# A change to a kernel

A Trainium2 kernel in raw Bass. Each change is traced through the code before it is run; then its result is given, and at the end why.

## The inputs

From the reference program:

~~~python
kernel_name = 'mk_macaron_d1_jaxref_r8_15e8fd'
_drawn_inputs = setup_inputs
def setup_inputs(seed: int=0):
    np.random.seed(seed)
    _w = jnp.asarray
    def _L0_attn_setup():
        import jax, jax.numpy as jnp
        import numpy as np
        D_MODEL = 128
        N_HEADS = 16
        WINDOW = 32
        SEQ = 512
        BATCH = 1
        NEG_INF = -1e+30
        key = jax.random.key(seed)
        ks = jax.random.split(key, 5)
        scale = 0.02
        inp = {'x': jax.random.normal(ks[0], (BATCH, SEQ, D_MODEL), jnp.float32)}
        for i, name in enumerate(['Wq', 'Wk', 'Wv', 'Wo']):
            inp[name] = jax.random.normal(ks[1 + i], (D_MODEL, D_MODEL), jnp.float32) * scale
        for name in ['bq', 'bk', 'bv', 'bo']:
            inp[name] = jnp.zeros((D_MODEL,), jnp.float32)
        return inp
    _L0_attn_in = _L0_attn_setup()
    def _L0_ffn_setup():
        import jax, jax.numpy as jnp
        import numpy as np
        D_MODEL = 128
        D_FF = 512
        NUM_EXPERTS = 8
        key = jax.random.key(seed)
        ks = jax.random.split(key, 8)
        scale_in = 1.0 / np.sqrt(D_MODEL)
        scale_ff = 1.0 / np.sqrt(D_FF)
        x = jax.random.normal(ks[0], (4, 256, D_MODEL), dtype=jnp.float32)
        gate_w = jax.random.uniform(ks[1], (NUM_EXPERTS, D_MODEL), jnp.float32, -scale_in, scale_in)
        gate_b = jax.random.uniform(ks[2], (NUM_EXPERTS,), jnp.float32, -scale_in, scale_in)
        expert_bias = jnp.zeros((NUM_EXPERTS,), dtype=jnp.float32)
        w1 = jax.random.uniform(ks[3], (NUM_EXPERTS, D_MODEL, D_FF), jnp.float32, -scale_in, scale_in)
        b1 = jax.random.uniform(ks[4], (NUM_EXPERTS, D_FF), jnp.float32, -scale_in, scale_in)
        w2 = jax.random.uniform(ks[5], (NUM_EXPERTS, D_FF, D_MODEL), jnp.float32, -scale_ff, scale_ff)
        b2 = jax.random.uniform(ks[6], (NUM_EXPERTS, D_MODEL), jnp.float32, -scale_ff, scale_ff)
        return {'x': x, 'gate_w': gate_w, 'gate_b': gate_b, 'expert_bias': expert_bias, 'w1': w1, 'b1': b1, 'w2': w2, 'b2': b2}
    _L0_ffn_in = _L0_ffn_setup()
    _d = {'L0_attn_x': _L0_attn_in['x'], 'L0_attn_Wq': _L0_attn_in['Wq'], 'L0_attn_bq': _L0_attn_in['bq'], 'L0_attn_Wk': _L0_attn_in['Wk'], 'L0_attn_bk': _L0_attn_in['bk'], 'L0_attn_Wv': _L0_attn_in['Wv'], 'L0_attn_bv': _L0_attn_in['bv'], 'L0_attn_Wo': _L0_attn_in['Wo'], 'L0_attn_bo': _L0_attn_in['bo'], 'L0_ffn_gate_w': _L0_ffn_in['gate_w'], 'L0_ffn_gate_b': _L0_ffn_in['gate_b'], 'L0_ffn_expert_bias': _L0_ffn_in['expert_bias'], 'L0_ffn_w1': _L0_ffn_in['w1'], 'L0_ffn_b1': _L0_ffn_in['b1'], 'L0_ffn_w2': _L0_ffn_in['w2'], 'L0_ffn_b2': _L0_ffn_in['b2']}
    _x0 = _d['L0_attn_x']
    _d['L0_attn_x'] = jax.random.normal(jax.random.fold_in(jax.random.key(seed), 1), (16, 256, 128), dtype=_x0.dtype)
    del _x0
    return _d
def setup_inputs(seed=0):
    import zlib
    import numpy as np
    out = dict(_drawn_inputs(seed))
    spreads = {'L0_attn_bq': (0.0, 0.8),
     'L0_attn_bk': (0.0, 0.8),
     'L0_attn_bv': (0.0, 0.301),
     'L0_attn_bo': (0.0, 0.1),
     'L0_ffn_expert_bias': (0.0, 0.1)}
    factors = {'L0_attn_Wq': 8.0, 'L0_attn_Wk': 8.0, 'L0_attn_Wv': 3.79}
    for name, (base, spread) in spreads.items():
        noise = np.random.default_rng([zlib.crc32(name.encode()), seed]).standard_normal(out[name].shape)
        drawn = base * np.exp(spread * noise) if base else spread * noise
        out[name] = jnp.asarray(drawn.astype(out[name].dtype))
    for name, factor in factors.items():
        out[name] = (out[name] * factor).astype(out[name].dtype)
    return out
~~~

## The kernel

This version passes the check below. Parts that the changes do not touch are left out, as marked.

~~~python
from contextlib import ExitStack
import numpy as np
import concourse.bass as bass
from concourse import mybir
F32 = mybir.dt.float32
BF16 = mybir.dt.bfloat16
I32 = mybir.dt.int32
ALU = mybir.AluOpType
ACT = mybir.ActivationFunctionType
AX = mybir.AxisListType
P = 128
BATCH, SEQ, D = 16, 256, 128
HEADS, HD, WINDOW = 16, 8, 32
EXPERTS, DFF = 8, 512
EPS = 1e-5
NEG = -1e30
TOKENS = BATCH * SEQ
TILES = TOKENS // P
HALF_TILES = TILES // 2
HALF_TOKENS = TOKENS // 2
GROUP = 4
GATES0 = TILES // GROUP
def gates(L, g):
    return g + 1 if L == 0 else GATES0 + 2 * g + 2
GROUPS = TILES // GROUP
FTILES = TILES + EXPERTS - 1
FIRST_TILES = -(-(HALF_TOKENS - EXPERTS * (P - 1)) // P)
FIRST_HALF = HALF_TILES + EXPERTS - 1
TABLE_TILE = 5
EBITS = 3
EDIGITS = 24 // EBITS
EWORDS = -(-FTILES // EDIGITS)
FC = DFF // P
QB = 32
NQB = SEQ // QB
G4 = HEADS // 4
KPAD = QB + SEQ
VW = QB + 4
SCALE = float(HD) ** -0.5
AHEAD = 4
REGION = TOKENS // P + 1
SPARE = EXPERTS * REGION
BLOCKS = SPARE + FTILES - TILES
SEGMENTS = 3 * EXPERTS
RING = 12
EBITS = 3
EDIGITS = 24 // EBITS
EWORDS = -(-FTILES // EDIGITS)
FC = DFF // P
QB = 32
NQB = SEQ // QB
G4 = HEADS // 4
KPAD = QB + SEQ
VW = QB + 4
SCALE = float(HD) ** -0.5
AHEAD = 4
CONSTS = {}
_at = 0
for _name, _n in (("ident", P), ("mask", 2 * QB), ("mask_first", 2 * QB), ("head_col", 4),
                  ("before", P), ("rank_down", EXPERTS), ("tile_steps", TILES), ("tile_ends", HALF_TILES),
# ... lines 61 to 66 left out
N_CONSTS = _at
def constants():
    c = np.zeros((P, N_CONSTS), np.float32)
    def put(name, a):
        at, n = CONSTS[name]
        c[:, at:at + n] = np.broadcast_to(a, (P, n))
# ... lines 73 to 94 left out
    put("segment_expert", np.tile(e, 3)[None, :])
    put("digit", np.tile(float(EXPERTS) ** np.arange(EDIGITS), EWORDS)[None, :])
    return c
ROW = D + 4
NO_TOKEN = TOKENS
def numbers():
    return (P * np.arange(TILES)[None, :] + np.arange(P)[:, None]).astype(np.int32)
def wait(eng, sem, value):
    if isinstance(value, int) and value <= 0:
        return
    eng.wait_ge(sem, value)
class Experts:
    def __init__(self, eng, name):
        self.eng = eng
        self.words = [eng.alloc_register(f"{name}_experts{w}") for w in range(EWORDS)]
    def load(self, table, w):
        self.eng.reg_load(self.words[w], table[0:1, w:w + 1])
    def of(self, J):
        j = J % FTILES
        e = (self.eng.snap(self.words[j // EDIGITS]) // EXPERTS ** (j % EDIGITS)) % EXPERTS
        return self.eng.snap(e, min_val=0, max_val=EXPERTS - 1)
class Chain:
    def __init__(self, eng, sem):
        self.eng, self.sem, self.k = eng, sem, 0
    def mark(self, ins):
        self.k += 1
        return ins.then_inc(self.sem, 1)
    def wait(self):
        self.eng.wait_ge(self.sem, self.k)
    def then(self, ins):
        self.mark(ins)
        self.wait()
def macaron(nc, x, Wq, bq, Wk, bk, Wv, bv, Wo, bo, gate_w, gate_b, expert_bias, w1, b1, w2, b2, consts, ids, out):
    with ExitStack() as ctx:
        def sb(name, shape, dt=F32):
            return ctx.enter_context(nc.sbuf_tensor(name, shape, dt))
        def sem(name):
            return ctx.enter_context(nc.semaphore(name))
        X = sb("X", [P, TILES, D])
        XN = sb("XN", [P, TILES, ROW])
        YG = sb("YG", [P, HALF_TILES, D])
# ... lines 136 to 139 left out
        WQ, WK, WV, WO = (sb(n, [P, D]) for n in ("WQ", "WK", "WV", "WO"))
        BQKV = sb("BQKV", [P, 3])
        BO = sb("BO", [P, D])
        GW = sb("GW", [P, EXPERTS])
        GB = sb("GB", [P, 2, EXPERTS])
        GBS = sb("GBS", [P, EXPERTS])
        C = sb("C", [P, N_CONSTS])
        def const(name):
            at, n = CONSTS[name]
            return C[:, at:at + n]
# ... lines 150 to 155 left out
        BQM = sb("BQM", [P, 4])
        GT = sb("GT", [P, 2, GROUP * D])
        L = sb("L", [P, TILES, EXPERTS])
# ... lines 159 to 202 left out
        IDS = sb("IDS", [P, TILES], I32)
        pads = sb("pads", [P, ROW])
        AN = sb("AN", [P, 2, 2, D])
        AT = sb("AT", [P, 2, SEQ])
        QH = sb("QH", [P, 2, NQB, 4 * QB])
        KS = sb("KS", [P, 2, KPAD])
        WVX = sb("WVX", [P, 4, 3, QB])
        VB = sb("VB", [P, 2, NQB * 2 * G4, VW])
        top = sb("top", [P, G4 * NQB])
        E = sb("E", [P, 2, G4 * NQB, QB])
        PT = sb("PT", [P, 2, G4 * NQB, QB])
        PU = sb("PU", [P, 2, G4 * NQB, QB])
        rden = sb("rden", [P, 2 * G4, 4])
        ON = sb("ON", [P, 2, D])
        OT = sb("OT", [P, SEQ])
        PS = ctx.enter_context(nc.psum_tensor("PS", [P, 8, 512], F32))
        BANK_ACT, BANK_DVE = 6, 7
        GATE_X_B, GATE_L_B = (BANK_ACT, 0), (BANK_DVE, 1)
        TURN_B, QK_B, V_B, O_B = 4, 5, 6, 7
        LOGITS_AT = 2 * G4 * VW
        RANK_AT, COUNT_AT = LOGITS_AT + 2 * EXPERTS, LOGITS_AT + 6 * EXPERTS
        RANK_B, COUNT_B = (2, 3), (5, 4)
        TABLE_AT = 2 * P
        TABLE_IN_O = COUNT_AT + EXPERTS
        XT_B, HA_B, HB_B, Y_B = (0, 1), (2, 3), (4, 5), (6, 7)
        xs_d = [nc.dram_tensor(f"sorted_x{L}", [BLOCKS * P, ROW], F32, kind="Internal").ap() for L in range(2)]
        y_d = nc.dram_tensor("y_by_token", [TOKENS, D], F32, kind="Internal").ap()
        x_d = x.rearrange("b s d -> (b s) d")
        out_d = out.rearrange("b s d -> (b s) d")
        x_loaded = [sem(f"x_loaded{g}") for g in range(GATES0)]
        w_gate = sem("w_gate_loaded")
        w_attention = sem("w_attention_loaded")
# ... lines 235 to 239 left out
        ids_loaded = sem("ids_loaded")
        y_back = [sem(f"y_back{q}") for q in range(GATES0)]
        x_mid = sem("x_after_ffn")
        out_stored = [sem(f"out_stored{h}") for h in range(2)]
        const_ready = sem("const_ready")
        const_half = sem("minus_half_ready")
        bufs_zeroed = sem("bufs_zeroed")
# ... lines 247 to 259 left out
        gl_full = sem("gl_full")
        gl_done = sem("gl_done")
# ... lines 262 to 304 left out
        N_GATE, N_ATTENTION = 5, 7
        block = ctx.enter_context(nc.Block())
        def done(J):
            return AHEAD + J + 1
        def slot_free(J):
            return AHEAD + J - 1
        def lap(J):
            return J // RING * 16
        def y_landed(eng, end):
            for s in range(RING):
                eng.wait_ge(y_scattered[s], 16 * len(range(s, end, RING)))
        @block.sync
        def _(sp):
            x_t = x_d.rearrange("(t p) d -> p t d", p=P)
            y_t = y_d.rearrange("(t p) d -> p t d", p=P)
            out_t = out_d.rearrange("(t p) d -> p t d", p=P)
            for G in range(GATES0):
                tiles = slice(G * GROUP, (G + 1) * GROUP)
                sp.dma_start(X[:, tiles, :], x_t[:, tiles, :]).then_inc(x_loaded[G], 16)
# ... lines 324 to 332 left out
            def store_pads(L):
                sp.wait_ge(pads_known, L + 1)
                for e in range(EXPERTS):
                    row = sp.value_load(pad_row[L][0:1, e:e + 1], min_val=0, max_val=(SPARE - 1) * P)
                    sp.dma_start(xs_d[L][bass.ds(row, P), :], pads[:]).then_inc(pads_stored[L], 16)
# ... lines 338 to 362 left out
            def store_x(b):
                sp.wait_ge(o_read, b + 1)
                sp.dma_start(out_t[:, 2 * b:2 * b + 2, :], X[:, 2 * b:2 * b + 2, :]
                             ).then_inc(out_stored[b * 2 // HALF_TILES], 16)
# ... lines 367 to 391 left out
        def _(pool):
# ... lines 393 to 397 left out
            pool.memset(eps[:], EPS)
            chain.then(pool.memset(minus_half[:], -0.5))
            pool.sem_inc(const_half, 1)
            pool.memset(VB[:], 0.0)
            pool.memset(KS[:], 0.0).then_inc(bufs_zeroed, 1)
            def scatter(L, tiles):
                pool.wait_ge(slots_ready, GROUPS * L + tiles[-1] // GROUP + 1)
                for t in tiles:
                    pool.indirect_dma_start(
                        out=xs_d[L], out_offset=bass.IndirectOffsetOnAxis(ap=slot[L][:, t:t + 1], axis=0),
                        in_=XN[:, t, :], in_offset=None).then_inc(scattered[L][t // HALF_TILES], 16)
            def add_y(J):
                L, j = divmod(J, FTILES)
                if L == 1 and j in (0, FIRST_TILES):
                    pool.wait_ge(out_stored[0 if j == 0 else 1], 16 * BATCH // 2)
                pool.wait_ge(y_ready, done(J))
                pool.indirect_dma_start(
                    out=out_d if L else y_d,
                    out_offset=bass.IndirectOffsetOnAxis(ap=xs[:, J % RING, D:D + 1].bitcast(I32), axis=0),
                    in_=ys[:, J % RING, :], in_offset=None, bounds_check=TOKENS - 1, oob_is_err=False,
                    compute_op=ALU.add if L else ALU.bypass).then_inc(y_scattered[J % RING], 16)
            def rsqrt(first, n):
                tiles = slice(first, first + n)
                chain.then(pool.tensor_tensor(var_eps[:, tiles], mv[:, tiles, 1], eps[:, tiles], ALU.add))
                return pool.tensor_tensor(rstd[:, tiles], var_eps[:, tiles], minus_half[:, tiles], ALU.pow)
            def gate_rsqrt(G, n):
                pool.wait_ge(gate_mv_ready, G + n)
                rsqrt(G * GROUP, n * GROUP).then_inc(gate_rstd_ready, n)
            def normalised(dst, b, k):
                pool.sem_inc(pool_waits, 1)
                chain.then(pool.tensor_tensor(dst, x_of(b), mv[:, k:k + 2, 0:1].broadcast_to([P, 2, D]), ALU.subtract))
                return pool.tensor_tensor(dst, dst, rstd[:, k:k + 2].unsqueeze(2).broadcast_to([P, 2, D]), ALU.mult)
            def x_of(b):
                return X[:, b * 2:b * 2 + 2, :]
            def mask_previous(b, s):
                pool.wait_ge(pt_ready, b + 1)
                wait(pool, pv_full, b - 1)
                pool.tensor_tensor(PU[:, s], PT[:, s], const("previous").unsqueeze(1).broadcast_to([P, G4 * NQB, QB]),
                                   ALU.mult).then_inc(pu_ready, 1)
            def step(b, s, have):
                p = (b - 7) // 2
                if 0 <= p < BATCH // 2:
                    first = p * GROUP + (b + 1) % 2 * 2
                    pool.wait_ge(gn_ready, GATES0 + 2 * p + 2)
                    scatter(1, range(first, first + 2))
                if have(-1):
                    mask_previous(b - 1, 1 - s)
                if have(3) or have(-3):
                    o = 1 - s
                    pool.wait_ge(mv_ready, b - FIRST_STEP)
                    chain.then(rsqrt(4 * o, 4))
                    if have(-3):
                        normalised(XN[:, 2 * b - 6:2 * b - 4, 0:D], b - 3, 4 * o + 2).then_inc(gn_ready, 1)
                    if have(3):
                        wait(pool, at_full, b + 2)
                        normalised(AN[:, o], b + 3, 4 * o).then_inc(an_ready, 1)
            for G in range(4):
                gate_rsqrt(G, 1)
            scatter(0, range(0, 4))
            gate_rsqrt(4, 4)
            for g in range(1, GROUPS):
                scatter(0, range(g * GROUP, (g + 1) * GROUP))
            pool.wait_ge(w_attention, 16 * N_ATTENTION)
            pool.wait_ge(const_ready, 1)
            wv = WV[:].rearrange("p (g r j) -> p r g j", r=4, j=HD)
            for t, sign in enumerate((-1.0, 1.0, 1.0)):
                for r in range(4):
                    pool.tensor_scalar(WVX[:, r, t, :].rearrange("p (g j) -> p g j", j=HD), wv[:, r], sign, None, ALU.mult)
            chain.then(pool.tensor_copy(VB[:, :, :, QB:VW].rearrange("p s m h -> p (s m) h"),
                                        const("quarter_col").unsqueeze(1).broadcast_to([P, 2 * NQB * 2 * G4, 4])))
            pool.sem_inc(weights_turned, 1)
            for h in range(2):
                pool.wait_ge(scattered[0][h], 16 * HALF_TILES)
            for j in range(FTILES):
                for b, at in AHEAD_STEPS:
                    if j == at + 1:
                        straight_step(step, b)
                add_y(j)
            attention_schedule(step, AHEAD_STEPS[-1][0] + 1)
            for b in range(3):
                straight_step(step, LAST_STEP + b)
            for J in range(FTILES, 2 * FTILES):
                add_y(J)
        @block.scalar
        def _(act):
            def setup(*loads):
                for dst, src in loads:
                    act.dma_start(dst, src).then_inc(w_gate, 16)
            setup((C[:], consts), (GW[:], gate_w))
            act.wait_ge(const_half, 1)
            nc.scalar.activation(warm[:], minus_half[:, 0:1], ACT.Identity)
            setup((GB[:, 0, :], gate_b.partition_broadcast(P)), (GB[:, 1, :], expert_bias.partition_broadcast(P)),
                  (BQKV[:, 0:1], bq.rearrange("(p o) -> p o", o=1)))
            act.dma_start(IDS[:], ids).then_inc(ids_loaded, 16)
            e = Experts(act, "act")
            for c in (xt_ready, w2_ready, ha_ready, gt_ready):
                act.sem_inc(c, AHEAD)
            def gate_norm(G):
                act.wait_ge(gate_scale_ready, G + 1)
                for tile in range(G * GROUP, (G + 1) * GROUP):
                    last = nc.scalar.activation(XN[:, tile, 0:D], X[:, tile, :], ACT.Identity,
                                                bias=minus_mean_rstd[:, tile:tile + 1], scale=rstd[:, tile:tile + 1])
                last.then_inc(gn_ready, 1)
            def gate_turned(G, s, n, bank):
                act.wait_ge(gx_full, G + 1)
                act.wait_ge(gl_full, AHEAD + G - 1)
                nc.scalar.copy(GT[:, s, 0:n * D], PS[:, bank, 0:n * D]).then_inc(gt_ready, 1)
            def ffn(L):
                first, end = L * FTILES, (L + 1) * FTILES
                def xte(J):
                    act.wait_ge(xt_full, done(J))
                    act.wait_ge(hb_full, slot_free(J))
                    nc.scalar.copy(xT[:, J % 2, :], PS[:, XT_B[J % 2], 0:P]).then_inc(xt_ready, 1)
                def relu(J):
                    s, expert = J % 2, e.of(J)
                    act.wait_ge(ha_full, done(J))
                    for c in range(FC // 2):
                        last = nc.scalar.activation(hT[:, s, c, :], PS[:, HA_B[s], c * P:(c + 1) * P], ACT.Relu,
                                                    bias=B1[:, bass.ds(expert, 1), c])
                    last.then_inc(ha_ready, 1)
# ... lines 518 to 529 left out
                relu(first)
                for J in range(first, end):
                    j = J + 1 - first
                    if j == FIRST_TILES:
                        act.wait_ge(route_ready, 2 * L + 2)
                    if j == FIRST_TILES or j % EDIGITS == 0 and FIRST_TILES < j < FTILES:
                        e.load(experts_of[2 * L + 1], j // EDIGITS)
                    if J + 2 < end:
                        xte(J + 2)
                    if J + 1 < end:
                        relu(J + 1)
                        place_w2(J + 1)
                act.sem_inc(act_phase, 1)
            def at_copy(b, s):
                act.wait_ge(at_full, b + 1)
                wait(act, v_full, b - 1)
                nc.scalar.copy(AT[:, s, :], PS[:, TURN_B, 0:SEQ]).then_inc(at_ready, 1)
            def qk_copy(b, s):
                act.wait_ge(qk_full, b + 1)
                wait(act, s_full, b - 1)
                for h in range(4):
                    nc.scalar.activation(QH[:, s, :, h * QB:(h + 1) * QB],
                                         PS[:, QK_B, 0:SEQ].rearrange("p (k q) -> p k q", q=QB), ACT.Identity,
                                         bias=BQM[:, h:h + 1], scale=const("head_col")[:, h:h + 1])
                nc.scalar.activation(KS[:, s, QB:KPAD], PS[:, QK_B, SEQ:2 * SEQ], ACT.Identity,
                                     bias=BQKV[:, 1:2]).then_inc(qk_ready, 1)
            def copy_previous(b, s):
                act.wait_ge(s_full, b + 1)
                wait(act, pt_ready, b - 1)
                nc.scalar.copy(E[:, s], PS[:, 0:G4, :].rearrange("p g (m w k) -> p (g m) w k", w=2, k=QB)[:, :, 0, :]
                               ).then_inc(s_half, 1)
            def exp(b, s):
                act.wait_ge(s_ready, b + 1)
                e2 = E[:, s].rearrange("p m k -> p (m k)")
                nc.scalar.activation(e2, e2, ACT.Exp, scale=SCALE).then_inc(e_ready, 1)
            def gate_copy(b, s, beside):
                act.wait_ge(gx_full, GATES0 + b + 1)
                if beside:
                    act.wait_ge(ot_full, b + 3)
                act.wait_ge(gl_full, AHEAD + GATES0 + b - 1)
                nc.scalar.copy(GT[:, s, 0:2 * D], PS[:, TURN_B, SEQ:2 * SEQ]).then_inc(gt_ready, 1)
            def ot_bias(b):
                act.wait_ge(ot_full, b + 1)
                wait(act, o_full, b)
                nc.scalar.activation(OT[:], PS[:, TURN_B, 0:SEQ], ACT.Identity, bias=BQKV[:, 2:3]).then_inc(ot_ready, 1)
            def values(b, s):
                act.wait_ge(v_full, b + 1)
                wait(act, pv_full, b - 1)
                for r in range(4):
                    rows = slice(32 * r, 32 * r + 32)
                    last = nc.scalar.copy(VB[rows, s, :, r * HD:(r + 1) * HD],
                                          PS[rows, V_B, :].rearrange("p (m j) -> p m j", j=HD))
                last.then_inc(v_ready, 1)
            def step(b, s, have):
                if have(2):
                    at_copy(b + 2, s)
                if have(0):
                    values(b, s)
                if have(1):
                    copy_previous(b + 1, 1 - s)
                if have(0):
                    exp(b, s)
                if have(2):
                    qk_copy(b + 2, s)
                if have(-3):
                    gate_copy(b - 3, 1 - s, have(-1))
                if have(-1):
                    ot_bias(b - 1)
            for h in range(2):
                first, end = 4 * h, 4 * h + 4
                gate_norm(first)
                gate_norm(first + 1)
                for G in range(first, end):
                    gate_turned(G, G % 2, GROUP, GATE_X_B[G % 2])
                    if G + 2 < end:
                        gate_norm(G + 2)
            act.wait_ge(w_ffn, 64)
            nc.scalar.mul(B2[:], B2[:], 0.5).then_inc(b2_halved, 1)
            act.sem_inc(act_phase, 1)
            ffn(0)
            act.wait_ge(w_attention, 16 * N_ATTENTION)
            act.wait_ge(weights_turned, 1)
            act.wait_ge(bufs_zeroed, 1)
            attention_schedule(step)
            act.sem_inc(act_phase, 1)
            ffn(1)
        @block.vector
        def _(dve):
            chain = Chain(dve, dve_step)
            e = Experts(dve, "dve")
            for c in (w1_ready, hb_ready, y_ready, gl_done):
                dve.sem_inc(c, AHEAD)
            def prepare_constants():
                def repeated(name, n):
                    return const(name).unsqueeze(1).broadcast_to([P, n, 2 * QB])
                def blocks(mask, at, n):
                    return mask[:, at * 2 * QB:(at + n) * 2 * QB].rearrange("p (m k) -> p m k", k=2 * QB)
                dve.wait_ge(w_gate, 16 * N_GATE)
                nc.vector.tensor_copy(repeated_b[:], const("repeated"))
                nc.vector.tensor_copy(before_b[:], const("before"))
                nc.vector.tensor_copy(region_b[:], const("region"))
                nc.vector.tensor_tensor(GBS[:], GB[:, 0, :], GB[:, 1, :], ALU.add)
                nc.vector.tensor_copy(blocks(mask_b, 0, 1), repeated("mask_first", 1))
                nc.vector.tensor_copy(blocks(mask_b, 1, NQB - 1), repeated("mask", NQB - 1))
                nc.vector.tensor_scalar(BQM[:], const("head_col"), BQKV[:, 0:1], None,
                                        ALU.mult).then_inc(const_ready, 1)
            def statistics(k, n):
                dve.sem_inc(norm_waits, 1)
                for t in range(k, k + n):
                    last = nc.vector.bn_aggr(mv[:, t, :], stats[:, t, :])
                return last
            def tile_statistics(tile, k):
                return nc.vector.bn_stats(stats[:, k, :], X[:, bass.ds(tile, 1), :].rearrange("p o d -> p (o d)"))
            def group_statistics(G):
                dve.wait_ge(x_loaded[G], 16)
                for tile in range(G * GROUP, (G + 1) * GROUP):
                    last = nc.vector.bn_stats(stats[:, tile, :], X[:, tile, :])
                chain.then(last)
                statistics(G * GROUP, GROUP).then_inc(gate_mv_ready, 1)
            def gate_scale(G, n):
                dve.wait_ge(gate_rstd_ready, G + n)
                tiles = slice(G * GROUP, (G + n) * GROUP)
                nc.vector.scalar_tensor_tensor(out=minus_mean_rstd[:, tiles], in0=mv[:, tiles, 0], scalar=-1.0,
                                               in1=rstd[:, tiles], op0=ALU.mult, op1=ALU.mult
                                               ).then_inc(gate_scale_ready, n)
            def gate_logits(G, tile, n, bank, at=2 * D):
                dve.wait_ge(gl_full, AHEAD + G + 1)
                nc.vector.tensor_tensor(
                    L[:, bass.ds(tile, n), :], PS[:, bank, at:at + n * EXPERTS].rearrange("p (t e) -> p t e", t=n),
                    GBS[:].unsqueeze(1).broadcast_to([P, n, EXPERTS]), ALU.add).then_inc(gl_done, 1)
            routing = Chain(dve, route_step)
            group_shape = [P, GROUP, EXPERTS]
            def route_top(L, g):
                dve.wait_ge(gl_done, AHEAD + gates(L, g))
                routing.mark(nc.vector.tensor_reduce(r_max[:], L_of(g), AX.X, ALU.max))
            def L_of(g):
                return L[:, g * GROUP:(g + 1) * GROUP, :]
            def route_tied(g):
                routing.wait()
                routing.mark(nc.vector.tensor_tensor(r_a[:], L_of(g), r_max[:].unsqueeze(2).broadcast_to(group_shape),
                                                     ALU.is_ge))
            def route_order():
                routing.wait()
                routing.mark(nc.vector.tensor_tensor(
                    r_b[:], r_a[:], const("rank_down").unsqueeze(1).broadcast_to(group_shape), ALU.mult))
            def route_first():
                routing.wait()
                routing.mark(nc.vector.tensor_reduce(r_top[:], r_b[:], AX.X, ALU.max))
# ... lines 678 to 682 left out
            def route_choice(L, g):
                route_top(L, g)
                route_tied(g)
                route_order()
                route_first()
                route_onehot(g)
            def route_own(L, g, bank, at):
                dve.wait_ge(rank_full, GROUPS * L + g + 1)
                return routing.mark(nc.vector.tensor_tensor(
                    r_c[:], PS[:, bank, at:at + GROUP * EXPERTS].rearrange("p (t e) -> p t e", e=EXPERTS),
                    onehot[:, g * GROUP:(g + 1) * GROUP, :], ALU.mult))
            def route_slot(L, g):
                routing.wait()
                nc.vector.tensor_reduce(slot[L][:, g * GROUP:(g + 1) * GROUP], r_c[:], AX.X, ALU.max
                                        ).then_inc(slots_ready, 1)
            def read_half(L, bank, at):
                dve.wait_ge(counted, 2 * L + 1)
                chain.mark(nc.vector.tensor_copy(r_half[:], PS[:, bank, at:at + EXPERTS]))
            def half_tiles():
                shape = [P, EXPERTS, HALF_TILES]
                chain.wait()
                counts = r_half[:].unsqueeze(2).broadcast_to(shape)
                nc.vector.tensor_copy(seg_block[:, 0], const("region"))
                chain.mark(nc.vector.tensor_tensor(
                    r_full[:], counts, const("tile_ends").unsqueeze(1).broadcast_to(shape), ALU.is_ge))
                chain.then(nc.vector.tensor_tensor(
                    r_steps[:, :, 0:HALF_TILES], counts,
                    const("tile_steps")[:, 0:HALF_TILES].unsqueeze(1).broadcast_to(shape), ALU.is_gt))
                nc.vector.tensor_reduce(r_tiles[:, 0], r_steps[:, :, 0:HALF_TILES], AX.X, ALU.add)
                chain.then(nc.vector.tensor_reduce(seg_n[:, 0], r_full[:], AX.X, ALU.add))
                nc.vector.tensor_tensor(seg_n[:, 1], r_tiles[:, 0], seg_n[:, 0], ALU.subtract)
                nc.vector.tensor_tensor(seg_block[:, 1], seg_n[:, 0], const("region"), ALU.add)
                chain.mark(nc.vector.tensor_tensor(seg_block[:, 2], r_tiles[:, 0], const("region"), ALU.add))
            def read_all(L, bank, at):
                dve.wait_ge(counted, 2 * L + 2)
                chain.mark(nc.vector.tensor_copy(r_all[:], PS[:, bank, at:at + EXPERTS]))
# ... lines 719 to 727 left out
            def segment_ends(n):
                chain.wait()
                shape = [P, n, EXPERTS, EXPERTS]
                earlier = const("earlier_expert").rearrange("p (e f) -> p e f", e=EXPERTS)
                chain.then(nc.vector.tensor_tensor(
                    seg_pre[:, 0:n], seg_n[:, 0:n].unsqueeze(2).broadcast_to(shape),
                    earlier.unsqueeze(1).broadcast_to(shape), ALU.mult))
                chain.mark(nc.vector.tensor_reduce(seg_end[:, 0:n], seg_pre[:, 0:n], AX.X, ALU.add))
                for k in range(1, n):
                    chain.wait()
                    chain.mark(nc.vector.tensor_scalar(seg_end[:, k], seg_end[:, k],
                                                       seg_end[:, k - 1, EXPERTS - 1:EXPERTS], None, ALU.add))
            def segment_of_tile(n):
                m = n * EXPERTS
                ends, counts, blocks = (a[:].rearrange("p k e -> p (k e)")[:, 0:m] for a in (seg_end, seg_n, seg_block))
                chain.wait()
                nc.vector.tensor_scalar(seg_over[:, 0:m], ends, const("tile_number"), None, ALU.is_le)
                chain.then(nc.vector.tensor_tensor(seg_first[:, 0:m], ends, counts, ALU.subtract))
                nc.vector.tensor_scalar(seg_begun[:, 0:m], seg_first[:, 0:m], const("tile_number"), None, ALU.is_le)
                nc.vector.tensor_tensor(seg_step[:, 0:m], blocks, seg_first[:, 0:m], ALU.subtract)
                chain.then(nc.vector.tensor_scalar(seg_base[:], seg_over[:, m - 1:m], float(SPARE - TILES),
                                                   const("tile_number"), ALU.mult, ALU.add))
                chain.then(nc.vector.tensor_tensor(seg_in[:, 0:m], seg_begun[:, 0:m], seg_over[:, 0:m], ALU.subtract))
                nc.vector.tensor_tensor(seg_own[:, 0, 0:m], seg_in[:, 0:m], seg_step[:, 0:m], ALU.mult)
                chain.mark(nc.vector.tensor_tensor(seg_own[:, 1, 0:m], seg_in[:, 0:m],
                                                   const("segment_expert")[:, 0:m], ALU.mult))
            def tile_table(n):
                chain.wait()
                chain.then(nc.vector.tensor_reduce(seg_sum[:], seg_own[:, :, 0:n * EXPERTS], AX.X, ALU.add))
                nc.vector.tensor_copy(table[:, 1:2], seg_sum[:, 1:2])
                chain.then(nc.vector.tensor_tensor(table[:, 0:1], seg_sum[:, 0:1], seg_base[:], ALU.add))
                dve.sem_inc(table_full, 1)
            def read_table(k, bank, at):
                dve.wait_ge(table_turned, k + 1)
                n = EWORDS * EDIGITS
                nc.vector.tensor_copy(block_of[k][0:1, :], PS[0:1, bank, at:at + n])
                chain.mark(nc.vector.tensor_tensor(
                    r_digits[0:1].rearrange("p w k -> p (w k)"), PS[0:1, bank, at + n:at + 2 * n],
                    const("digit")[0:1, :], ALU.mult))
            def expert_words(k):
                chain.wait()
                chain.then(nc.vector.tensor_reduce(r_words[0:1], r_digits[0:1], AX.X, ALU.add))
                chain.then(nc.vector.tensor_copy(experts_of[k][0:1, :], r_words[0:1]))
                dve.sem_inc(route_ready, 1)
            def place_w1(J):
                expert = e.of(J)
                nc.vector.tensor_copy(w1s[:, J % 2, :], W1[:, bass.ds(expert, 1), :].rearrange("p o f -> p (o f)")
                                      ).then_inc(w1_ready, 1)
# ... lines 776 to 781 left out
            def ffn(L, meanwhile):
                first, end = L * FTILES, (L + 1) * FTILES
                def relu(J):
                    s, expert = J % 2, e.of(J)
# ... lines 786 to 801 left out
                relu(first)
                for J in range(first, end):
                    meanwhile(J - first)
                    j = J + 2 - first
                    if j == FIRST_TILES or j % EDIGITS == 0 and FIRST_TILES < j < FTILES:
                        e.load(experts_of[2 * L + 1], j // EDIGITS)
                    if J + 2 < end:
                        place_w1(J + 2)
                    if J + 1 < end:
                        relu(J + 1)
                    add_b2(J)
# ... lines 813 to 818 left out
            def pack(b, s):
                sc = PS[:, 0:G4, :].rearrange("p g (m w k) -> p (g m) w k", w=2, k=QB)
                dve.wait_ge(s_half, b + 1)
                nc.vector.tensor_tensor(E[:, s], E[:, s], sc[:, :, 1, :], ALU.max).then_inc(s_read, 1)
            def row_max(b, s):
                dve.wait_ge(s_read, b + 1)
                dve.sem_inc(norm_waits, 1)
                chain.mark(nc.vector.tensor_reduce(top[:], E[:, s], AX.X, ALU.max))
            def subtract_max(b, s):
                chain.wait()
                nc.vector.tensor_tensor(E[:, s], E[:, s], top[:].unsqueeze(2).broadcast_to([P, G4 * NQB, QB]),
                                        ALU.subtract).then_inc(s_ready, 1)
            def turn(b, s):
                dve.wait_ge(e_ready, b + 1)
                wait(dve, pv_full, b - 1)
                nc.vector.transpose(PT[:, s], E[:, s]).then_inc(pt_ready, 1)
# ... lines 835 to 848 left out
            def step(b, s, have):
                if have(0):
                    pack(b, s)
                    row_max(b, s)
                slots = (b - 6) // 2 if b % 2 == 0 and 0 <= b - 6 else None
                choice = (b - 5) // 2 if b % 2 and 0 <= b - 5 else None
                if have(-4):
                    dve.wait_ge(gl_full, AHEAD + GATES0 + b - 3)
                if have(-2):
                    residual(b - 2)
# ... lines 859 to 864 left out
                if have(-4):
                    gate_logits(GATES0 + b - 4, (b - 4) * 2, 2, O_B, LOGITS_AT)
                if have(4):
                    add_ffn(b + 4)
                if slots is not None:
                    route_slot(1, slots)
                if choice is not None:
                    route_top(1, choice)
                if have(0):
                    subtract_max(b, s)
                if choice is not None:
                    route_tied(choice)
                if have(4):
                    dve.wait_ge(x_mid, b + 5)
                    dve.sem_inc(norm_waits, 1)
                    for t in range(2):
                        last = tile_statistics((b + 4) * 2 + t, 4 * s + t)
                if choice is not None:
                    route_order()
                if have(-2):
                    dve.wait_ge(o_read, b - 1)
                    dve.sem_inc(norm_waits, 1)
                    for t in range(2):
                        last = tile_statistics((b - 2) * 2 + t, 4 * s + 2 + t)
                if choice is not None:
                    route_first()
                if have(4) or have(-2):
                    chain.then(last)
                    wait(dve, an_ready, min(b + 3, BATCH))
                    if have(-4):
                        dve.wait_ge(gn_ready, GATES0 + b - 3)
                    first, end = 0 if have(4) else 2, 4 if have(-2) else 2
                    statistics(4 * s + first, end - first).then_inc(mv_ready, 1)
                if choice is not None:
                    route_onehot(choice)
                if have(-1):
                    normalise(b - 1)
                if have(0):
                    turn(b, s)
                if b == COUNT_STEP:
                    half_tiles()
                    segment_ends(1)
                if b == COUNT_STEP + 1:
                    segment_of_tile(1)
                    tile_table(1)
                if b == COUNT_STEP + 2:
                    expert_words(2)
            group_statistics(0)
            group_statistics(1)
            gate_scale(0, 1)
            group_statistics(2)
            gate_scale(1, 1)
            group_statistics(3)
            gate_scale(2, 1)
            prepare_constants()
            gate_scale(3, 1)
            dve.wait_ge(ids_loaded, 16)
            nc.vector.tensor_copy(XN[:, :, D:D + 1].bitcast(I32), IDS[:].unsqueeze(2))
            nc.vector.memset(XN[:, :, D + 1:ROW], 0.0)
            group_statistics(4)
            for G in range(GATES0):
                gate_logits(G, G * GROUP, GROUP, GATE_L_B[G % 2])
                route_choice(0, G)
                if G == 0:
                    group_statistics(5)
                route_own(0, G, RANK_B[G % 2], 0)
                route_slot(0, G)
                if G == 0:
                    group_statistics(6)
                    group_statistics(7)
                if G == 1:
                    gate_scale(4, 4)
                if G == 3:
                    read_half(0, COUNT_B[0], 0)
                    half_tiles()
                    segment_ends(1)
                    segment_of_tile(1)
                    tile_table(1)
                    read_table(0, COUNT_B[0], TABLE_AT)
                    expert_words(0)
            read_all(0, COUNT_B[1], 0)
            chain.wait()
            dve.sem_inc(dve_phase, 1)
            begin_ffn(0)
            dve.wait_ge(b2_halved, 1)
            def rest_of_tables(L, j):
                if j == 1:
                    all_tiles(L)
                if j == 2:
                    segment_ends(3)
                if j == 3:
                    segment_of_tile(3)
                if j == 4:
                    tile_table(3)
                if j == TABLE_TILE + 1:
                    expert_words(2 * L + 1)
            def beside_first(j):
                rest_of_tables(0, j)
                for b, at in AHEAD_STEPS:
                    if j == at:
                        straight_step(step, b)
            ffn(0, beside_first)
            dve.sem_inc(dve_phase, 1)
            attention_schedule(step, AHEAD_STEPS[-1][0] + 1)
            begin_ffn(1)
            dve.wait_ge(counted, 4)
            route_own(1, GROUPS - 1, O_B, RANK_AT)
            route_slot(1, GROUPS - 1)
            read_all(1, O_B, COUNT_AT)
            chain.wait()
            dve.sem_inc(dve_phase, 1)
            ffn(1, lambda j: rest_of_tables(1, j))
        @block.tensor
        def _(pe):
            for c in (xt_full, ha_full, hb_full, y_full, gl_full):
                pe.sem_inc(c, AHEAD)
            def mm(*a, **k):
                return nc.tensor.matmul(*a, skip_group_check=True, **k)
            def gate_turn(G, tile, n, bank, at=0):
                pe.wait_ge(gn_ready, G + 1)
                for t in range(n):
                    last = nc.tensor.transpose(PS[:, bank, at + t * P:at + (t + 1) * P], XN[:, tile + t, 0:D], ident)
                last.then_inc(gx_full, 1)
            def gate_mm(G, s, n, bank, at=2 * D):
                pe.wait_ge(gt_ready, AHEAD + G + 1)
                for t in range(n):
                    last = mm(PS[:, bank, at + t * EXPERTS:at + (t + 1) * EXPERTS], GT[:, s, t * P:(t + 1) * P],
                              GW[:], start=True, stop=True)
                last.then_inc(gl_full, 1)
            def rank(L, g, bank, at):
                pe.wait_ge(oh_ready, GROUPS * L + g + 1)
                own = onehot[:, g * GROUP:(g + 1) * GROUP, :].rearrange("p t e -> p (t e)")
                n = GROUP * EXPERTS
                mm(PS[:, bank, at:at + n], before_b[:], own, start=True, stop=False)
                for t in range(g * GROUP):
                    mm(PS[:, bank, at:at + n], ones_b[:], onehot[:, t, :].unsqueeze(1).broadcast_to([P, GROUP, EXPERTS]),
                       start=False, stop=False)
# ... lines 1002 to 1005 left out
            def count(n, bank, at):
                for t in range(n):
                    last = mm(PS[:, bank, at:at + EXPERTS], ones_b[:], onehot[:, t, :], start=(t == 0), stop=(t == n - 1))
                last.then_inc(counted, 1)
            def turn_table(k, bank, at):
                pe.wait_ge(table_full, k + 1)
                n = EWORDS * EDIGITS
                for c in range(2):
                    last = mm(PS[0:1, bank, at + c * n:at + (c + 1) * n], table[:, c:c + 1], ident[:, 0:n],
                              start=True, stop=True)
                last.then_inc(table_turned, 1)
            def ffn(L, between):
                first, end = L * FTILES, (L + 1) * FTILES
                def turn_x(J):
                    pe.wait_ge(xs_loaded[J % RING], lap(J) + 16)
                    nc.tensor.transpose(PS[:, XT_B[J % 2], 0:P], xs[:, J % RING, 0:D], ident).then_inc(xt_full, 1)
# ... lines 1022 to 1045 left out
                between()
                for J in range(first, end):
                    if J + 2 < end:
                        turn_x(J + 2)
                    if J + 1 < end:
                        up(J + 1)
                    down(J)
# ... lines 1053 to 1057 left out
            def project_qk(b, s):
                pe.wait_ge(at_ready, b + 1)
                mm(PS[:, QK_B, 0:SEQ], WQ[:], AT[:, s, :], start=True, stop=True)
                mm(PS[:, QK_B, SEQ:2 * SEQ], WK[:], AT[:, s, :], start=True, stop=True).then_inc(qk_full, 1)
# ... lines 1062 to 1098 left out
            def turn_o(b):
                pe.wait_ge(on_ready, b + 1)
                for t in range(2):
                    last = nc.tensor.transpose(PS[:, TURN_B, t * P:(t + 1) * P], ON[:, t, :], ident)
                last.then_inc(ot_full, 1)
            def project_o(b):
                pe.wait_ge(ot_ready, b + 1)
                for t in range(2):
                    mm(PS[:, O_B, t * D:(t + 1) * D], ident[:, 0:1].broadcast_to([P, P]), BO[:], start=True, stop=False)
                    last = mm(PS[:, O_B, t * D:(t + 1) * D], OT[:, t * P:(t + 1) * P], WO[:],
                              start=False, stop=True)
                last.then_inc(o_full, 1)
            def step(b, s, have):
                if have(-3) and (have(-2) or have(-4)):
                    pe.wait_ge(o_read, b - 2)
                if have(-5) and (have(-2) or have(-4)):
                    pe.wait_ge(gl_done, AHEAD + GATES0 + b - 4)
                if have(-2):
                    pe.wait_ge(on_ready, b - 1)
                    project_o(b - 2)
                if b % 2 == 0 and 0 <= b - 6:
                    rank(1, (b - 6) // 2, O_B, RANK_AT)
                if b == COUNT_STEP:
                    count(HALF_TILES, O_B, COUNT_AT)
                if b == COUNT_STEP + 2:
                    turn_table(2, O_B, TABLE_IN_O)
                if have(-4):
                    gate_mm(GATES0 + b - 4, s, 2, O_B, LOGITS_AT)
                if have(2):
                    wait(pe, ot_ready, b - 1 if have(-2) else 0)
                    turn_a(b + 2, s)
                if have(1):
                    scores(b + 1, 1 - s)
                if have(-1):
                    if have(-2):
                        pe.wait_ge(o_read, b - 1)
                    if have(-4):
                        pe.wait_ge(gl_done, AHEAD + GATES0 + b - 3)
                    wait(pe, on_ready, b - 1 if have(-2) else 0)
                    weigh(b - 1, 1 - s)
                if have(2):
                    wait(pe, qk_ready, b + 2 if have(1) else 0)
                    project_qk(b + 2, s)
                if have(1):
                    pe.wait_ge(at_ready, b + 2)
                    wait(pe, v_ready, b + 1 if have(0) else 0)
                    project_v(b + 1, 1 - s)
                if have(-3):
                    if have(2):
                        pe.wait_ge(at_ready, b + 3)
                    elif have(-2):
                        pe.wait_ge(ot_ready, b - 1)
                    else:
                        pe.wait_ge(gt_ready, AHEAD + GATES0 + b - 3)
                    gate_turn(GATES0 + b - 3, 2 * b - 6, 2, TURN_B, SEQ)
                if have(-1):
                    if have(2):
                        pe.wait_ge(at_ready, b + 3)
                    elif have(-2):
                        pe.wait_ge(ot_ready, b - 1)
                    turn_o(b - 1)
            pe.wait_ge(w_gate, 16 * N_GATE)
            pe.wait_ge(const_ready, 1)
            def gate_group(G):
                pe.wait_ge(gt_ready, AHEAD + G - 1)
                gate_turn(G, G * GROUP, GROUP, GATE_X_B[G % 2])
            def gate_product(G):
                pe.wait_ge(gl_done, AHEAD + G - 1)
                gate_mm(G, G % 2, GROUP, GATE_L_B[G % 2])
            def gate_rank(G):
                rank(0, G, RANK_B[G % 2], 0)
                if G == 3:
                    count(HALF_TILES, COUNT_B[0], 0)
                if G == 7:
                    count(TILES, COUNT_B[1], 0)
            for h in range(2):
                first, end = 4 * h, 4 * h + 4
                gate_group(first)
                gate_product(first)
                for G in range(first, end):
                    if G + 1 < end:
                        gate_group(G + 1)
                        gate_product(G + 1)
                    gate_rank(G)
                if h == 0:
                    turn_table(0, COUNT_B[0], TABLE_AT)
            pe.wait_ge(w_ffn, 64)
            pe.wait_ge(act_phase, 1)
            pe.wait_ge(dve_phase, 1)
            ffn(0, lambda: None)
            pe.wait_ge(y_ready, done(FTILES - 1))
            pe.wait_ge(act_phase, 2)
            pe.wait_ge(dve_phase, 2)
            pe.wait_ge(w_attention, 16 * N_ATTENTION)
            pe.wait_ge(weights_turned, 1)
            attention_schedule(step)
            pe.wait_ge(gl_done, AHEAD + GATES0 + BATCH)
            pe.wait_ge(act_phase, 3)
            def last_ranks():
                rank(1, GROUPS - 1, O_B, RANK_AT)
                count(TILES, O_B, COUNT_AT)
                pe.wait_ge(dve_phase, 3)
            ffn(1, last_ranks)
FIRST_STEP, LAST_STEP = -4, BATCH + 4
AHEAD_STEPS = ((-4, 32), (-3, 33), (-2, 35))
COUNT_STEP = 13
def straight_step(step, b):
    step(b, b % 2, lambda k: 0 <= b + k < BATCH)
def attention_schedule(step, first=FIRST_STEP):
    for b in range(first, LAST_STEP):
        straight_step(step, b)
_INS = ["L0_attn_x", "L0_attn_Wq", "L0_attn_bq", "L0_attn_Wk", "L0_attn_bk", "L0_attn_Wv", "L0_attn_bv",
        "L0_attn_Wo", "L0_attn_bo", "L0_ffn_gate_w", "L0_ffn_gate_b", "L0_ffn_expert_bias", "L0_ffn_w1",
        "L0_ffn_b1", "L0_ffn_w2", "L0_ffn_b2"]
def kernel(**inputs):
    import concourse.bacc as bacc
    from concourse.bass_utils import run_bass_kernel_spmd
    nc = bacc.Bacc("TRN2", target_bir_lowering=False, num_devices=1)
    arrays, args = {}, []
    for name, a in [(n, inputs[n]) for n in _INS] + [("constants", constants()), ("numbers", numbers())]:
        a = np.asarray(a)
        if name == "L0_ffn_gate_w":
            a = a.T
        if name == "L0_ffn_b1":
            a = a.reshape(EXPERTS, FC, P).transpose(2, 0, 1)
        a = np.ascontiguousarray(a)
        arrays[f"in_{name}"] = a
        args.append(nc.dram_tensor(f"in_{name}", a.shape, mybir.dt.from_np(a.dtype), kind="ExternalInput").ap())
    args.append(nc.dram_tensor("out_x", (BATCH, SEQ, D), F32, kind="ExternalOutput").ap())
    macaron(nc, *args)
    r = run_bass_kernel_spmd(nc, [arrays], core_ids=[0])
    return r.results[0]["out_x"]
~~~

## The check

Each version is built for the chip and then run in the instruction-level simulator with its race detector on. The run must end, and the outputs must be finite and agree with the reference within bounds. A version can fail by a data race, a semaphore race, a deadlock, NaN or inf, wrong values, a read of memory that it has not written, or a refusal by the build. The simulator fills memory that was never written with NaN and refuses most reads of bytes that still belong to an earlier tile.

## Change 1, to the kernel above

~~~diff
--- before.py
+++ after.py
@@ -453,9 +453,10 @@
                         normalised(AN[:, o], b + 3, 4 * o).then_inc(an_ready, 1)
             for G in range(4):
                 gate_rsqrt(G, 1)
-            scatter(0, range(0, 4))
+            for g in range(2):
+                scatter(0, range(g * GROUP, (g + 1) * GROUP))
             gate_rsqrt(4, 4)
-            for g in range(1, GROUPS):
+            for g in range(2, GROUPS):
                 scatter(0, range(g * GROUP, (g + 1) * GROUP))
             pool.wait_ge(w_attention, 16 * N_ATTENTION)
             pool.wait_ge(const_ready, 1)
@@ -595,14 +596,15 @@
                     gate_copy(b - 3, 1 - s, have(-1))
                 if have(-1):
                     ot_bias(b - 1)
-            for h in range(2):
-                first, end = 4 * h, 4 * h + 4
-                gate_norm(first)
-                gate_norm(first + 1)
-                for G in range(first, end):
-                    gate_turned(G, G % 2, GROUP, GATE_X_B[G % 2])
-                    if G + 2 < end:
-                        gate_norm(G + 2)
+            gate_norm(0)
+            gate_norm(1)
+            for G in range(GATES0):
+                gate_turned(G, G % 2, GROUP, GATE_X_B[G % 2])
+                if G == 3:
+                    gate_norm(4)
+                    gate_norm(5)
+                elif G + 2 < GATES0 and G != 2:
+                    gate_norm(G + 2)
             act.wait_ge(w_ffn, 64)
             nc.scalar.mul(B2[:], B2[:], 0.5).then_inc(b2_halved, 1)
             act.sem_inc(act_phase, 1)
@@ -921,25 +923,30 @@
             dve.wait_ge(ids_loaded, 16)
             nc.vector.tensor_copy(XN[:, :, D:D + 1].bitcast(I32), IDS[:].unsqueeze(2))
             nc.vector.memset(XN[:, :, D + 1:ROW], 0.0)
-            group_statistics(4)
+            dve.wait_ge(const_ready, 1)
+            gate_logits(0, 0, GROUP, GATE_L_B[0])
             for G in range(GATES0):
-                gate_logits(G, G * GROUP, GROUP, GATE_L_B[G % 2])
                 route_choice(0, G)
                 if G == 0:
+                    group_statistics(4)
+                if G == 1:
                     group_statistics(5)
+                    group_statistics(6)
+                    group_statistics(7)
+                if G == 3:
+                    gate_scale(4, 4)
+                elif G + 1 < GATES0:
+                    gate_logits(G + 1, (G + 1) * GROUP, GROUP, GATE_L_B[(G + 1) % 2])
                 route_own(0, G, RANK_B[G % 2], 0)
                 route_slot(0, G)
-                if G == 0:
-                    group_statistics(6)
-                    group_statistics(7)
-                if G == 1:
-                    gate_scale(4, 4)
                 if G == 3:
                     read_half(0, COUNT_B[0], 0)
                     half_tiles()
                     segment_ends(1)
                     segment_of_tile(1)
                     tile_table(1)
+                    gate_logits(4, 4 * GROUP, GROUP, GATE_L_B[0])
+                if G == 4:
                     read_table(0, COUNT_B[0], TABLE_AT)
                     expert_words(0)
             read_all(0, COUNT_B[1], 0)
@@ -1158,7 +1165,6 @@
                         pe.wait_ge(ot_ready, b - 1)
                     turn_o(b - 1)
             pe.wait_ge(w_gate, 16 * N_GATE)
-            pe.wait_ge(const_ready, 1)
             def gate_group(G):
                 pe.wait_ge(gt_ready, AHEAD + G - 1)
                 gate_turn(G, G * GROUP, GROUP, GATE_X_B[G % 2])
@@ -1171,17 +1177,21 @@
                     count(HALF_TILES, COUNT_B[0], 0)
                 if G == 7:
                     count(TILES, COUNT_B[1], 0)
-            for h in range(2):
-                first, end = 4 * h, 4 * h + 4
-                gate_group(first)
-                gate_product(first)
-                for G in range(first, end):
-                    if G + 1 < end:
-                        gate_group(G + 1)
-                        gate_product(G + 1)
-                    gate_rank(G)
-                if h == 0:
+            gate_group(0)
+            gate_group(1)
+            gate_product(0)
+            pe.wait_ge(const_ready, 1)
+            for G in range(GATES0):
+                if G + 1 < GATES0 and G != 3:
+                    gate_product(G + 1)
+                gate_rank(G)
+                if G == 3:
+                    gate_group(4)
+                    gate_group(5)
+                    gate_product(4)
                     turn_table(0, COUNT_B[0], TABLE_AT)
+                elif G + 2 < GATES0 and G != 2:
+                    gate_group(G + 2)
             pe.wait_ge(w_ffn, 64)
             pe.wait_ge(act_phase, 1)
             pe.wait_ge(dve_phase, 1)
~~~

### Trace

1. The hunks in order.
- Pool: `scatter(0, range(4, 8))` moves ahead of `gate_rsqrt(4, 4)`. It touches `slots_ready`, `scattered`, `gate_rstd_ready`.
- ACT: the two half loops become one. `gate_norm(4)` and `gate_norm(5)` follow `gate_turned(3)`. It touches `XN`, `GT`, banks 6/0, `gn_ready`, `gt_ready`.
- DVE: a self-wait on `const_ready` is added. `gate_logits(G+1)` goes between choice G and own G. Statistics 4 moves into G=0, 5 to 7 into G=1, `gate_scale(4,4)` into G=3, `read_table` into G=4. Banks 7/1, 2/3 and 5 are concerned.
- PE: `const_ready` moves behind `gate_product(0)`, and turns run two groups ahead of ranks.

2. Does each index occur once? DVE logits: 0 before the loop; 1, 2, 3 in G=0..2; 4 at the end of G=3; 5, 6, 7 in G=4..6. PE turns: 0, 1, then 2, 3 in G=0, 1; 4, 5 in G=3; 6, 7 in G=4, 5. PE products: 0, then 1, 2, 3; 4 in G=3; 5, 6, 7. ACT norms: 0, 1, 2, 3, then 4, 5 after copy 3, and 6, 7 after copies 4, 5. Every group occurs once and ascending, so the counted waits keep their meaning.

3. First trips, for deadlock. `gt_ready`, `gl_full` and `gl_done` start at 4; `gx_full` and `gn_ready` at 0. PE turn 0 wants gt 3 and gn 1; turn 1 wants gt 4 and gn 2. ACT runs norms 0 and 1 first, and DVE has issued scales 0 to 3 without needing PE. Copy 0 wants gx 1 and gl_full 3, and gives gt 5. Product 0 wants gl_done 3 and gt 5, and gives gl_full 5. DVE logits 0 waits 5 and gives gl_done 5. Choice 0 waits `AHEAD + gates(0, 0)` = 5. Product 1 wants gl_done 4 and gt 6, which copy 1 gives from gx 2 and gl_full 4. It precedes rank 0 on PE, so DVE's logits 1 ahead of own 0 is met. This part moves.

4. Middle trips. PE turn 2 (gt 5, gn 3) follows rank 0; norm 2 follows copy 0. Product 2 wants gl_done 5 and gt 7; copy 2 wants gx 3 and gl_full 5. DVE in G=1 waits gl_full 7, which precedes rank 1 on PE. G=2: product 3 wants gl_done 6 and gt 8; copy 3 wants gx 4 and gl_full 6. Turn 3 was issued in G=1 with gt 6 and gn 4. All are met.

5. The turning point, G=3. DVE choice 3 wants gl_done 8, given by logits 3. `gate_scale(4, 4)` waits `gate_rstd_ready` 8. Could Pool be stuck in the newly advanced scatter? That scatter waits `slots_ready` 2, which DVE gave at the end of G=1. Pool's next wait is `gate_mv_ready` 8, also given in G=1 by statistics 5, 6, 7. No cycle. Scale then gives `gate_scale_ready` 8. PE runs rank 3 and count on oh_ready, then turn 4 wants gt 7 and gn 5, turn 5 gt 8 and gn 6; ACT norms 4 and 5 need only the scale. Product 4 wants gl_done 7 and gt 9; copy 4 wants gx 5 and gl_full 7. `turn_table` wants `table_full` 1, which DVE raises before logits 4 (gl_full 9). Nothing on the PE side before product 4 needs DVE's later work.

6. Last trips. PE G=4: product 5 wants gl_done 8 and gt 10 (copy 5: gx 6, gl_full 8), then rank 4 and turn 6 (gt 9, gn 7). DVE G=4 gets gl_full 10, `rank_full` 5, then `table_turned` 1. Copy 6 wants gx 7 and gl_full 9; copy 7 wants gx 8, from turn 7 in PE G=5, and gl_full 10. Product 7 wants gl_done 10, logits 5. G=7 has only rank and `count(TILES)`; `read_all` waits `counted` 2. The chain finishes.

7. PSUM reuse. Turn G rewrites the bank of G-2 under gt 4+G-1, exactly copy G-2 done. Product G rewrites its logits bank under gl_done 4+G-1, exactly logits G-2 done. With logits one ahead, DVE reads bank 1 while PE writes rank 0 in bank 2: different banks. The Trainium skill's PSUM page asks for guarding by bank and quadrant, and these waits do that.

8. Rank banks 2/3: must rank G follow own G-2? `oh_ready` G+1 comes from choice G, which DVE issues after own G-1 and slot G-1. Slot G-1 waited on own G-1 through `routing.wait()`, and choice G waits on later counts. Lines 1002 to 1005 and `route_onehot` are left out, but neither is changed. Bank 5: half counts are read by `read_half`, whose result feeds `table_full`; `turn_table` waits for that; `read_table` waits `table_turned`. Final counts go to bank 4, so a delayed `read_table` meets no writer. ffn's use of bank 5 waits `dve_phase` 1.

9. The `const_ready` move: who reads an unready constant? Turns and product 0 on PE read `XN`, `ident`, `GT` and `GW`. `GW` and `C` are covered by `w_gate` 80, five loads of 16. The definition of `ident` is left out; `prepare_constants` does not write it. `before_b` is first read in rank 0, behind the moved wait. `GBS` is read by logits 0 on DVE. The Trainium skill's VectorE page warns that the DRAIN does not secure a same-engine read-after-write, so this needs a wait: `dve.wait_ge(const_ready, 1)` stands in front, attached to an instruction five places after the `GBS` add, with in-order completion on the strict FIFO. It closes.

10. SBUF reuse on the new order. `GT[:, s]` is rewritten by copy G under gl_full 4+G-1, product G-2 done. `r_c` is written by own G after slot G-1 read it, in order with `routing` waits between. `gate_logits(G + 1)` writes another slice of `L`, and increments only `gl_done`; choice G+1 waits exactly 5+G. Own G reads onehot behind `rank_full`, which follows `oh_ready`. `chain` and `routing` counts are formed in program order, so moving blocks keeps them consistent.

11. Statistics: group G reads X after `x_loaded[G]`, writes its own slices of `stats` and `mv`, and `chain.then` guards `bn_aggr`. `gate_scale(4,4)` reads `mv` behind Pool's rstd, which waited all eight increments. `table` and `r_digits` have no other writer between G=3 and `read_table`.

12. Scatter of tiles 4 to 7: XN columns 0:D come from norm 1, ordered by gn, gx, gt, gl_full and the DVE chain into `slots_ready` 2. Columns from D on precede on DVE. The `scattered[0][0]` total is still 16 tiles times 16. Pool computes rstd for groups 4 to 7 on disjoint slices from those tiles.

13. Weighing: no cycle, bank overlap or uncovered read appears. The riskiest new access is DVE's read of `GBS` with PE's early product, closed by the added `const_ready` wait; the second is the G=3 junction, closed by Pool needing only `slots_ready` 2. The forecast is that the version passes.

Verdict before the run: it passes the check (chance of passing: 92 in 100).

### Result

The version passed the check. It also gave the right result on a Trainium2 chip.

## Why change 1 passed

A near version failed with a data race:

~~~text
RaceCondition: Single-core race (core 0)
READ(GBS) without proper synchronization with prior op WRITE(GBS) which is DVE instruction #39, but this READ is only synchronized with DVE instructions through #34.
Prior Instruction I-6129 : DVE TensorTensor out=[dt.float32@GBS_set:[[8, 128], [1, 8]]] in=[dt.float32@GB_set:[[16, 128], [1, 8]], dt.float32@GB_set+8:[[16, 128], [1, 8]]] op=AluOpType.add 
Current Instruction I-6139 : DVE TensorTensor wait:S[gl_full]>=5 out=[dt.float32@L_set:[[256, 128], [1, 32]]] in=[dt.float32@PS_set+3840:[[4096, 128], [1, 32]], dt.float32@GBS_set:[[8, 128], [0, 4], [1, 8]]] op=AluOpType.add  update:S[gl_done]++1
~~~

From that version to this one:

~~~diff
--- before.py
+++ after.py
@@ -601,5 +601,8 @@
             for G in range(GATES0):
                 gate_turned(G, G % 2, GROUP, GATE_X_B[G % 2])
-                if G + 2 < GATES0:
+                if G == 3:
+                    gate_norm(4)
+                    gate_norm(5)
+                elif G + 2 < GATES0 and G != 2:
                     gate_norm(G + 2)
             act.wait_ge(w_ffn, 64)
@@ -921,4 +924,5 @@
             nc.vector.tensor_copy(XN[:, :, D:D + 1].bitcast(I32), IDS[:].unsqueeze(2))
             nc.vector.memset(XN[:, :, D + 1:ROW], 0.0)
+            dve.wait_ge(const_ready, 1)
             gate_logits(0, 0, GROUP, GATE_L_B[0])
             for G in range(GATES0):
~~~

The easiest place to break is the first read of `GBS` in `gate_logits(0, ...)` on DVE. In the starting kernel, PE ran `pe.wait_ge(const_ready, 1)` before any turn or product. `gl_full` 5 therefore already implied that `prepare_constants` had finished. The change moves that PE wait behind `gate_product(0)`, so `gl_full` 5 says nothing about `GBS`. The new `dve.wait_ge(const_ready, 1)` restores the order, since the increment sits on the `BQM` instruction behind the `GBS` add.

The near version lacks that line. Its message names the pair: I-6129 writes `GBS`, and I-6139, which waits only for `gl_full` 5, reads it while synchronised through DVE #34, short of #39. The rule that the DRAIN does not secure a same-engine read-after-write comes from the Trainium skill's VectorE page, and the message shows that this pair on DVE lacked synchronization.

The ACT hunk removes a separate cycle (not run). In the near version `gate_norm(4)` stands before copy 3 and needs `gate_scale_ready` 5. DVE gives that only after choice 3, which needs `gl_done` 8, hence product 3 and `gt_ready` 8 from copy 3.

The trace in hindsight. The forecast was right. Step 9 decided it by closing the `GBS` read; step 5 closed the G=3 junction. Two details are false. Step 9: "five places after the `GBS` add"; the `BQM` instruction is three places after it (two mask copies, then `BQM`). Step 10: "choice G+1 waits exactly 5+G"; `AHEAD + gates(0, G + 1)` is 6+G, and 5+G belongs to choice G. Neither undoes its step's conclusion. Steps 8 and 9 leaned partly on left-out lines (`rank`, `route_onehot`, the definition of `ident`); the pass settles those doubts for the checker, and the chip gave the right result too.

To carry over. When a wait on one engine is moved later, list every read on other engines that was ordered only through that wait, including a read on the engine that wrote the data. When a producer's step is moved later, check that no consumer queued ahead of the work it depends on waits for it.
